# Restructured matmul order and waits of the weight-fold phase on the tensor engine

A Trainium2 kernel in raw Bass, reviewed for correctness before it was run.

## The reference

~~~python
import numpy as np
import jax
import jax.numpy as jnp
def _softmax(x, axis=-1):
    return jax.nn.softmax(x, axis=axis)
def _gelu(x):
    return jax.nn.gelu(x, approximate=True)
def _silu(x):
    return jax.nn.silu(x)
def _sigmoid(x):
    return jax.nn.sigmoid(x)
def _layernorm(x, axis=-1, eps=1e-05):
    m = jnp.mean(x, axis=axis, keepdims=True)
    v = jnp.var(x, axis=axis, keepdims=True)
    return (x - m) / jnp.sqrt(v + eps)
def _scatter_add(tgt, idx, src, axis=0):
    return tgt.at[idx].add(src)
def _segment_sum(src, seg, n):
    return jax.ops.segment_sum(src, seg, n)
kernel_name = 'mk_adaln_ffn_d1_seqx_r8_17c719'
def setup_inputs(seed: int=0):
    np.random.seed(seed)
    _w = jnp.asarray
    def _rec_inputs():
        import jax
        import jax.numpy as jnp
        _rk = jax.random.key(seed)
        x = -0.000125 + 0.9999 * jax.random.normal(jax.random.fold_in(_rk, 1), (32, 32, 512), jnp.float32)
        _lenS = 32 - jax.random.randint(jax.random.fold_in(_rk, 7), (32,), 0, max(1, 32 // 4) + 1, jnp.int32)
        _lenS2 = 32 - jax.random.randint(jax.random.fold_in(_rk, 8), (32,), 0, max(1, 32 // 4) + 1, jnp.int32)
        itok_B_0_7 = jax.random.randint(jax.random.fold_in(_rk, 11), (32,), 0, 8, jnp.int32)
        return (x, itok_B_0_7)
    x, itok_B_0_7 = _rec_inputs()
    def _L0_cond_setup():
        import jax, jax.numpy as jnp
        import numpy as np
        TOP_K = 2
        LANG_BIAS = 5.0
        SCALING = 32.0 / 16.0
        LANGUAGE_PAD_ID = -1
        key = jax.random.key(seed)
        ks = jax.random.split(key, 6)
        B, T, D, O, E, R = (4, 256, 512, 512, 8, 16)
        x = jax.random.normal(ks[0], (B, T, D), dtype=jnp.float32)
        language_ids = jax.random.randint(ks[1], (B,), 0, E).astype(jnp.int64)
        W = jax.random.normal(ks[2], (O, D), dtype=jnp.float32) * (1.0 / np.sqrt(D))
        Wr = jax.random.normal(ks[3], (E, D), dtype=jnp.float32) * (1.0 / np.sqrt(D))
        A = jax.random.normal(ks[4], (E, R, D), dtype=jnp.float32) * (1.0 / np.sqrt(D))
        Bm = jax.random.normal(ks[5], (O, R), dtype=jnp.float32) * 0.0
        Bm = jnp.broadcast_to(Bm, (E, O, R)) + jax.random.normal(ks[5], (E, O, R), dtype=jnp.float32) * 0.02
        return {'x': x, 'language_ids': language_ids, 'W': W, 'Wr': Wr, 'A': A, 'B': Bm}
    _L0_cond_all = _L0_cond_setup()
    _L0_cond_in = {k: v for k, v in _L0_cond_all.items() if k in ('W', 'Wr', 'A', 'B')}
    del _L0_cond_all
    def _L0_ffn_setup():
        import jax, jax.numpy as jnp
        import numpy as np
        C_CLAMP = 0.5
        EPS = 1e-06
        key = jax.random.key(seed)
        ks = jax.random.split(key, 6)
        B_, S, D, O, R, E = (4, 256, 512, 512, 16, 8)
        x = jax.random.normal(ks[0], (B_, S, D), dtype=jnp.float32)
        W = jax.random.normal(ks[1], (O, D), dtype=jnp.float32) * (1.0 / np.sqrt(D))
        b = jax.random.normal(ks[2], (O,), dtype=jnp.float32) * 0.01
        A = jax.random.normal(ks[3], (E, D, R), dtype=jnp.float32) * (1.0 / np.sqrt(D))
        Bm = jax.random.normal(ks[4], (E, R, O), dtype=jnp.float32) * (1.0 / np.sqrt(R))
        p_scores = jax.random.uniform(ks[5], (E,), dtype=jnp.float32)
        return {'x': x, 'W': W, 'b': b, 'A': A, 'B': Bm, 'p_scores': p_scores}
    _L0_ffn_all = _L0_ffn_setup()
    _L0_ffn_in = {k: v for k, v in _L0_ffn_all.items() if k in ('W', 'b', 'A', 'B', 'p_scores')}
    del _L0_ffn_all
    return {'x': x, 'itok_B_0_7': itok_B_0_7, 'L0_cond_W': _L0_cond_in['W'], 'L0_cond_Wr': _L0_cond_in['Wr'], 'L0_cond_A': _L0_cond_in['A'], 'L0_cond_B': _L0_cond_in['B'], 'L0_ffn_W': _L0_ffn_in['W'], 'L0_ffn_b': _L0_ffn_in['b'], 'L0_ffn_A': _L0_ffn_in['A'], 'L0_ffn_B': _L0_ffn_in['B'], 'L0_ffn_p_scores': _L0_ffn_in['p_scores']}
def reference(x, itok_B_0_7, L0_cond_W, L0_cond_Wr, L0_cond_A, L0_cond_B, L0_ffn_W, L0_ffn_b, L0_ffn_A, L0_ffn_B, L0_ffn_p_scores):
    import jax
    import jax.numpy as jnp
    def _L0_cond_ref(x, language_ids, W, Wr, A, B):
        import jax, jax.numpy as jnp
        import numpy as np
        TOP_K = 2
        LANG_BIAS = 5.0
        SCALING = 32.0 / 16.0
        LANGUAGE_PAD_ID = -1
        base = jnp.einsum('btd,od->bto', x, W)
        E = Wr.shape[0]
        logits = jnp.einsum('btd,ed->bte', x.astype(jnp.float32), Wr.astype(jnp.float32))
        expert_targets = language_ids
        valid = expert_targets >= 0
        tgt = jnp.where(valid, expert_targets, 0)
        bias = jax.nn.one_hot(tgt, E, dtype=logits.dtype) * LANG_BIAS
        bias = jnp.where(valid[:, None], bias, 0.0)
        logits = logits + bias[:, None, :]
        topw, topi = jax.lax.top_k(logits, TOP_K)
        weights = jax.nn.softmax(topw, axis=-1)
        gates = jnp.sum(jax.nn.one_hot(topi, E, dtype=weights.dtype) * weights[..., None], axis=-2)
        gates = gates.astype(x.dtype)
        h = jnp.einsum('btd,erd->bter', x, A)
        lora_out = jnp.einsum('bter,bte,eor->bto', h, gates, B)
        return base + SCALING * lora_out
    def _L0_ffn_ref(x, W, b, A, B, p_scores):
        import jax, jax.numpy as jnp
        import numpy as np
        C_CLAMP = 0.5
        EPS = 1e-06
        z = jnp.einsum('bsd,od->bso', x, W) + b
        u = jnp.einsum('bsd,edr->ebsr', x, A)
        m = jnp.einsum('ebsr,ero,e->bso', u, B, p_scores)
        norm_z = jnp.linalg.norm(z, axis=-1, keepdims=True)
        norm_m = jnp.linalg.norm(m, axis=-1, keepdims=True)
        gamma = jnp.minimum(C_CLAMP * norm_z / (norm_m + EPS), 1.0)
        return z + gamma * m
    x = x + _L0_ffn_ref(_L0_cond_ref(x, itok_B_0_7, L0_cond_W, L0_cond_Wr, L0_cond_A, L0_cond_B), L0_ffn_W, L0_ffn_b, L0_ffn_A, L0_ffn_B, L0_ffn_p_scores)
    return x
_drawn_inputs = setup_inputs
def setup_inputs(seed=0):
    import zlib
    import numpy as np
    out = dict(_drawn_inputs(seed))
    spreads = {}
    factors = {'L0_cond_Wr': 5.04, 'L0_ffn_b': 8.0}
    for name, (base, spread) in spreads.items():
        noise = np.random.default_rng([zlib.crc32(name.encode()), seed]).standard_normal(out[name].shape)
        drawn = base * np.exp(spread * noise) if base else spread * noise
        out[name] = jnp.asarray(drawn.astype(out[name].dtype))
    for name, factor in factors.items():
        out[name] = (out[name] * factor).astype(out[name].dtype)
    return out
~~~

## The kernel before

This version passed the check below.

~~~python
from contextlib import ExitStack
import concourse.bass as bass
import concourse.mybir as mybir
ALU = mybir.AluOpType
ACT = mybir.ActivationFunctionType
AX_X = mybir.AxisListType.X
F32 = mybir.dt.float32
BF16 = mybir.dt.bfloat16
F32R = mybir.dt.float32r
I32 = mybir.dt.int32
U32 = mybir.dt.uint32
P = 128
LANG_BIAS = 5.0
SCALING = 32.0 / 16.0
C_CLAMP = 0.5
EPS = 1e-6
def lora_ffn_kernel(nc: bass.Bass, x_tok, xa_0, x_1, w_fold, ffn_B, ffn_b, p_rows, lang, out):
    T, D = x_tok.shape
    ER, O = ffn_B.shape
    KC = D // P
    FC = KC + 1
    W = D + ER
    NT = T // P
    HT = NT // 2
    HALF = HT * P
    HL = xa_0.shape[2] - HALF
    E = HL - ER
    R = ER // E
    assert D == O == HALF == 512 and ER == P and FC * P == W
    HI, LO = 0, 1
    PRODUCTS = ((HI, HI), (HI, LO), (LO, HI))
    PIECES = [(0, 0, 512, 0, 0), (0, 512, 128, 1, 0), (1, 0, 384, 1, 128), (1, 384, 256, 2, 0),
              (2, 0, 256, 2, 256), (2, 256, 384, 3, 0), (3, 0, 384, 4, 0), (3, 384, 256, 5, 0),
              (4, 0, 256, 5, 256), (4, 256, 384, 6, 0)]
    assert sum(p[2] for p in PIECES) == FC * W
    HL_BANK = (4, 0)
    M_BANKS = (0, 1)
    Z_BANKS = (4, 5, 6)
    GT_BANK = (7, 2)
    U_BANK = (7, 3)
    M_SUM_BANKS = PIECES[-1][3] + 1
    def in_bank(bank):
        return [p for p in PIECES if p[3] == bank]
    def banks_of_block(b):
        return max(p[3] for p in PIECES if p[0] == b) + 1
    SPLITS = ["x0 0 first", "x0 0 rest", "x0 1", "x0 2", "x0 3", "out 0", "in 0", "out 1", "in 1", "out 2", "in 2", "out 3", "in 3",
              "x1", "B"]
    SIDES = {"in": slice(0, W), "out": slice(W, 2 * W)}
    LAST_COLS = (slice(0, O // 2), slice(O // 2, O))
    FIRST, REST = slice(0, HL + P), slice(HL + P, HL + HALF)
    def split_no(name):
        return SPLITS.index(name) + 1
    with ExitStack() as ctx:
        def sb(name, shape, dt):
            return ctx.enter_context(nc.sbuf_tensor(name, shape, dt))
        def sem(name):
            return ctx.enter_context(nc.semaphore(name))
        xa_f = sb("xa_f", [P, KC, HL + HALF], F32)
        x1_f = sb("x1_f", [P, KC, HALF], F32)
        fold_f = sb("fold_f", [P, KC, 2 * W], F32)
        B_f = sb("B_f", [P, O], F32)
        x_out = sb("x_out", [P, NT, D], F32)
        bias_b = sb("bias_b", [P, O], F32)
        p_col = sb("p_col", [P, 1], F32)
        lang_i = sb("lang_i", [P, NT], I32)
        xa = sb("xa", [P, KC, 2, HL + HALF], F32R)
        x1 = sb("x1", [P, 2, KC, HALF], F32R)
        fold = sb("fold", [P, KC, 2, 2 * W], F32R)
        pB_f = sb("pB_f", [P, O], F32)
        pB = sb("pB", [P, 2, O], F32R)
        M = sb("M", [P, FC, 2, W], F32R)
        gt = sb("gt", [P, 2, 2, HALF], F32R)
        u = sb("u", [P, 2, 2, HALF], F32R)
        idle = sb("idle", [P, 512], BF16)
        ident = sb("ident", [P, P], F32)
        experts = sb("experts", [P, E], F32)
        lang_hit = sb("lang_hit", [P, NT, E], F32)
        lang_bias = sb("lang_bias", [P, NT, E], F32)
        hl_part = sb("hl_part", [P, NT, HL], F32)
        hl = sb("hl", [P, NT, HL], F32)
        logits = sb("logits", [P, NT, E], F32)
        top8 = sb("top8", [P, NT, 8], F32)
        top8_at = sb("top8_at", [P, NT, 8], U32)
        top_at = sb("top_at", [P, NT, 2], F32)
        margin = sb("margin", [P, NT], F32)
        e_margin = sb("e_margin", [P, NT], F32)
        half_den = sb("half_den", [P, NT], F32)
        weight = sb("weight", [P, NT, 2], F32)
        chosen = sb("chosen", [P, NT, 2, E], F32)
        chosen_w = sb("chosen_w", [P, NT, 2, E], F32)
        gates = sb("gates", [P, NT, E], F32)
        gated = sb("gated", [P, NT, ER], F32)
        z_b = sb("z_b", [P, 3, O], F32)
        square = fold_f[:, 0:2, 0:O]
        norm2 = sb("norm2", [P, NT, 2], F32)
        norm = sb("norm", [P, NT, 2], F32)
        m_den = sb("m_den", [P, NT], F32)
        m_inv = sb("m_inv", [P, NT], F32)
        gamma = sb("gamma", [P, NT], F32)
        ps = ctx.enter_context(nc.psum_tensor("ps", [P, 8, 512], F32))
        xa_first_in = sem("xa_first_in")
        xa_in = [sem(f"xa_in{k}") for k in range(KC)]
        out0_in = sem("out0_in")
        fold_in = [sem(f"fold_in{k}") for k in range(KC)]
        x1_in = sem("x1_in")
        xt_in = [sem(f"xt_in{h}") for h in range(2)]
        B_in = sem("B_in")
        bias_in = sem("bias_in")
        p_in = sem("p_in")
        lang_in = sem("lang_in")
        hi_done = sem("hi_done")
        lo_done = sem("lo_done")
        pB_done = sem("pB_done")
        idle_zeroed = sem("idle_zeroed")
        zeroed = sem("zeroed")
        ident_done = sem("ident_done")
        experts_done = sem("experts_done")
        M_summed = sem("M_summed")
        M_hi_done = sem("M_hi_done")
        M_lo_done = sem("M_lo_done")
        hl_done = sem("hl_done")
        hl_part_done = sem("hl_part_done")
        hl_summed = sem("hl_summed")
        gate_step = sem("gate_step")
        margin_done = sem("margin_done")
        exp_done = sem("exp_done")
        gated_done = sem("gated_done")
        gt_done = sem("gt_done")
        gt_hi_done = sem("gt_hi_done")
        gt_lo_done = sem("gt_lo_done")
        u_done = sem("u_done")
        u_hi_done = sem("u_hi_done")
        u_lo_done = sem("u_lo_done")
        z_done = sem("z_done")
        m_done = sem("m_done")
        zb_done = sem("zb_done")
        z_squared = sem("z_squared")
        m_squared = sem("m_squared")
        norm_done = sem("norm_done")
        gamma_step = sem("gamma_step")
        xz_done = sem("xz_done")
        out_done = sem("out_done")
        stored = sem("stored")
        block = ctx.enter_context(nc.Block())
        @block.sync
        def _(sp):
            sp.dma_start(xa_f[:, 0, FIRST], xa_0[0][:, FIRST]).then_inc(xa_first_in, 16)
            sp.dma_start(xa_f[:, 0, REST], xa_0[0][:, REST]).then_inc(xa_in[0], 16)
            for k in range(1, KC):
                sp.dma_start(xa_f[:, k, :], xa_0[k]).then_inc(xa_in[k], 16)
            sp.dma_start(fold_f[:, 0, SIDES["out"]], w_fold[0][:, SIDES["out"]]).then_inc(out0_in, 16)
            sp.dma_start(fold_f[:, 0, SIDES["in"]], w_fold[0][:, SIDES["in"]]).then_inc(fold_in[0], 16)
            for k in range(1, KC):
                sp.dma_start(fold_f[:, k, :], w_fold[k]).then_inc(fold_in[k], 16)
            sp.dma_start(x1_f[:], x_1).then_inc(x1_in, 16)
            sp.dma_start(B_f[:], ffn_B).then_inc(B_in, 16)
            sp.dma_start(bias_b[:], ffn_b.partition_broadcast(P)).then_inc(bias_in, 16)
            x_rows = x_tok.rearrange("(t p) d -> p t d", p=P)
            for h in range(2):
                tiles = slice(h * HT, (h + 1) * HT)
                sp.dma_start(x_out[:, tiles, :], x_rows[:, tiles, :]).then_inc(xt_in[h], 16)
            for t in range(NT - 1):
                sp.wait_ge(out_done, t + 1)
                sp.dma_start(out[t * P:(t + 1) * P, :], x_out[:, t, :]).then_inc(stored, 16)
            for n, cols in enumerate(LAST_COLS):
                sp.wait_ge(out_done, NT + n)
                sp.dma_start(out[T - P:T, cols], x_out[:, NT - 1, cols]).then_inc(stored, 16)
            sp.wait_ge(stored, 16 * (NT - 1 + len(LAST_COLS)))
        @block.gpsimd
        def _(pool):
            pool.dma_start(lang_i[:], lang).then_inc(lang_in, 16)
            pool.dma_start(p_col[:], p_rows).then_inc(p_in, 16)
            pool.memset(ident[:], 0.0).then_inc(zeroed, 1)
            pool.iota(experts[:], pattern=[[1, E]], base=0, channel_multiplier=0,
                      allow_small_or_imprecise_dtypes=True).then_inc(experts_done, 1)
            pool.wait_ge(zeroed, 1)
            pool.affine_select(out=ident[:], in_=ident[:], compare_op=ALU.not_equal, fill=1.0, base=0,
                               pattern=[[-1, P]], channel_multiplier=1).then_inc(ident_done, 1)
            for t in range(NT):
                if t % HT == 0:
                    pool.wait_ge(xt_in[t // HT], 16)
                pool.wait_ge(zb_done, t + 1)
                pool.tensor_tensor(x_out[:, t, :], x_out[:, t, :], z_b[:, t % 3, :], ALU.add).then_inc(xz_done, 1)
        @block.scalar
        def _(act):
            def split_hi(hi, raw, landed):
                act.wait_ge(landed, 16)
                act.activation(hi, raw, ACT.Copy).then_inc(hi_done, 1)
            def hl_high_low(half):
                act.wait_ge(hl_done, half + 1)
                act.activation(hl_part[:, half * HT:(half + 1) * HT, :], ps[:, HL_BANK[half]:HL_BANK[half] + HT, HL:2 * HL],
                               ACT.Copy).then_inc(hl_part_done, 1)
            def exp_margin(half):
                act.wait_ge(margin_done, half + 1)
                tiles = slice(half * HT, (half + 1) * HT)
                act.activation(e_margin[:, tiles], margin[:, tiles], ACT.Exp).then_inc(exp_done, 1)
            def M_high(bank):
                act.wait_ge(M_summed, bank + 1)
                for b, c, w, _, at in in_bank(bank):
                    i = act.activation(M[:, b, HI, c:c + w], ps[:, bank, at:at + w], ACT.Copy)
                i.then_inc(M_hi_done, 1)
            def gated_high(half):
                act.wait_ge(gt_done, half + 1)
                act.activation(gt[:, half, HI, :], ps[:, GT_BANK[half], :], ACT.Copy).then_inc(gt_hi_done, 1)
            def u_high(half):
                act.wait_ge(u_done, half + 1)
                act.activation(u[:, half, HI, :], ps[:, U_BANK[half], :], ACT.Copy).then_inc(u_hi_done, 1)
            def square_z(t):
                act.wait_ge(zb_done, t + 1)
                if t >= 1:
                    act.wait_ge(z_squared, t)
                act.activation(square[:, 0, :], z_b[:, t % 3, :], ACT.Square,
                               accum_out=norm2[:, t, 0:1]).then_inc(z_squared, 1)
            def square_m(t):
                act.wait_ge(m_done, t + 1)
                if t >= 1:
                    act.wait_ge(m_squared, t)
                act.activation(square[:, 1, :], ps[:, M_BANKS[t % 2], :], ACT.Square,
                               accum_out=norm2[:, t, 1:2]).then_inc(m_squared, 1)
                act.wait_ge(z_squared, t + 1)
                act.wait_ge(m_squared, t + 1)
                act.activation(norm[:, t, :], norm2[:, t, :], ACT.Sqrt).then_inc(norm_done, 1)
            split_hi(xa[:, 0, HI, FIRST], xa_f[:, 0, FIRST], xa_first_in)
            split_hi(xa[:, 0, HI, REST], xa_f[:, 0, REST], xa_in[0])
            for k in range(1, KC):
                split_hi(xa[:, k, HI, :], xa_f[:, k, :], xa_in[k])
            for k in range(KC):
                for side in ("out", "in"):
                    cols = SIDES[side]
                    split_hi(fold[:, k, HI, cols], fold_f[:, k, cols], out0_in if (side, k) == ("out", 0) else fold_in[k])
                if k == 0:
                    hl_high_low(0)
            exp_margin(0)
            split_hi(x1[:, HI], x1_f[:], x1_in)
            act.wait_ge(p_in, 16)
            act.wait_ge(B_in, 16)
            act.activation(pB_f[:], B_f[:], ACT.Copy, scale=p_col[:, 0:1]).then_inc(pB_done, 1)
            act.wait_ge(pB_done, 1)
            act.activation(pB[:, HI, :], pB_f[:], ACT.Copy).then_inc(hi_done, 1)
            gated_high(0)
            for bank in range(M_SUM_BANKS):
                M_high(bank)
            hl_high_low(1)
            exp_margin(1)
            square_z(0)
            u_high(0)
            square_z(1)
            square_m(0)
            square_z(2)
            square_m(1)
            gated_high(1)
            square_z(3)
            square_m(2)
            square_z(4)
            square_m(3)
            u_high(1)
            square_z(5)
            square_m(4)
            square_m(5)
            square_z(6)
            square_m(6)
            square_m(7)
        @block.vector
        def _(dve):
            steps = {gate_step: 0, gamma_step: 0}
            def step(s, instruction):
                steps[s] += 1
                instruction.then_inc(s, 1)
                dve.wait_ge(s, steps[s])
            def split_lo(name, lo, raw, hi):
                dve.wait_ge(hi_done, split_no(name))
                dve.tensor_tensor(lo, raw, hi.bitcast(F32), ALU.subtract).then_inc(lo_done, 1)
            def language_bias():
                dve.wait_ge(lang_in, 16)
                dve.wait_ge(experts_done, 1)
                ids = lang_i[:].unsqueeze(2).broadcast_to([P, NT, E])
                nums = experts[:].unsqueeze(1).broadcast_to([P, NT, E])
                step(gate_step, dve.tensor_tensor(lang_hit[:], ids, nums, ALU.is_equal))
                step(gate_step, dve.tensor_scalar(lang_bias[:], lang_hit[:], LANG_BIAS, None, ALU.mult))
            def hl_sum(half):
                tiles = slice(half * HT, (half + 1) * HT)
                dve.wait_ge(hl_part_done, half + 1)
                dve.tensor_tensor(hl[:, tiles, :], ps[:, HL_BANK[half]:HL_BANK[half] + HT, 0:HL], hl_part[:, tiles, :],
                                  ALU.add).then_inc(hl_summed, 1)
            def gate_half(half):
                tiles = slice(half * HT, (half + 1) * HT)
                dve.wait_ge(hl_summed, half + 1)
                step(gate_step, dve.tensor_tensor(logits[:, tiles, :], hl[:, tiles, ER:HL], lang_bias[:, tiles, :],
                                                  ALU.add))
                for t in range(half * HT, (half + 1) * HT):
                    i = dve.max(top8[:, t, :], logits[:, t, :])
                step(gate_step, i)
                dve.tensor_tensor(margin[:, tiles], top8[:, tiles, 1], top8[:, tiles, 0],
                                  ALU.subtract).then_inc(margin_done, 1)
                for t in range(half * HT, (half + 1) * HT):
                    i = dve.max_index(top8_at[:, t, :], top8[:, t, :], logits[:, t, :])
                step(gate_step, i)
                step(gate_step, dve.tensor_copy(top_at[:, tiles, :], top8_at[:, tiles, 0:2]))
                nums = experts[:].unsqueeze(1).unsqueeze(1).broadcast_to([P, HT, 2, E])
                at = top_at[:, tiles, :].unsqueeze(3).broadcast_to([P, HT, 2, E])
                step(gate_step, dve.tensor_tensor(chosen[:, tiles], nums, at, ALU.is_equal))
                dve.wait_ge(exp_done, half + 1)
                step(gate_step, dve.tensor_scalar(half_den[:, tiles], e_margin[:, tiles], 1.0, 1.0 / SCALING,
                                                  ALU.add, ALU.mult))
                step(gate_step, dve.reciprocal(weight[:, tiles, 0], half_den[:, tiles]))
                step(gate_step, dve.tensor_tensor(weight[:, tiles, 1], e_margin[:, tiles], weight[:, tiles, 0],
                                                  ALU.mult))
                wb = weight[:, tiles, :].unsqueeze(3).broadcast_to([P, HT, 2, E])
                step(gate_step, dve.tensor_tensor(chosen_w[:, tiles], chosen[:, tiles], wb, ALU.mult))
                step(gate_step, dve.tensor_tensor(gates[:, tiles, :], chosen_w[:, tiles, 0, :],
                                                  chosen_w[:, tiles, 1, :], ALU.add))
                dve.tensor_tensor(gated[:, tiles, :].rearrange("p t (e r) -> p t e r", e=E),
                                  hl[:, tiles, 0:ER].rearrange("p t (e r) -> p t e r", e=E),
                                  gates[:, tiles, :].unsqueeze(3).broadcast_to([P, HT, E, R]),
                                  ALU.mult).then_inc(gated_done, 1)
            def M_low(bank):
                dve.wait_ge(M_hi_done, bank + 1)
                for b, c, w, _, at in in_bank(bank):
                    i = dve.tensor_tensor(M[:, b, LO, c:c + w], ps[:, bank, at:at + w],
                                          M[:, b, HI, c:c + w].bitcast(F32), ALU.subtract)
                i.then_inc(M_lo_done, 1)
            def gated_low(half):
                dve.wait_ge(gt_hi_done, half + 1)
                dve.tensor_tensor(gt[:, half, LO, :], ps[:, GT_BANK[half], :], gt[:, half, HI, :].bitcast(F32),
                                  ALU.subtract).then_inc(gt_lo_done, 1)
            def u_low(half):
                dve.wait_ge(u_hi_done, half + 1)
                dve.tensor_tensor(u[:, half, LO, :], ps[:, U_BANK[half], :], u[:, half, HI, :].bitcast(F32),
                                  ALU.subtract).then_inc(u_lo_done, 1)
            def add_bias(t):
                dve.wait_ge(z_done, t + 1)
                if t == 0:
                    dve.wait_ge(bias_in, 16)
                if t >= 3:
                    dve.wait_ge(z_squared, t - 2)
                    dve.wait_ge(xz_done, t - 2)
                dve.tensor_tensor(z_b[:, t % 3, :], ps[:, Z_BANKS[t % 3], :], bias_b[:], ALU.add).then_inc(zb_done, 1)
            def finish(t):
                dve.wait_ge(norm_done, t + 1)
                step(gamma_step, dve.tensor_scalar(m_den[:, t:t + 1], norm[:, t, 1:2], EPS, 1.0 / C_CLAMP,
                                                   ALU.add, ALU.mult))
                step(gamma_step, dve.reciprocal(m_inv[:, t:t + 1], m_den[:, t:t + 1]))
                step(gamma_step, dve.tensor_scalar(gamma[:, t:t + 1], norm[:, t, 0:1], m_inv[:, t:t + 1], 1.0,
                                                   ALU.mult, ALU.min))
                dve.wait_ge(xz_done, t + 1)
                for cols in LAST_COLS if t == NT - 1 else (slice(0, O),):
                    dve.scalar_tensor_tensor(out=x_out[:, t, cols], in0=ps[:, M_BANKS[t % 2], cols],
                                             scalar=gamma[:, t:t + 1], in1=x_out[:, t, cols],
                                             op0=ALU.mult, op1=ALU.add).then_inc(out_done, 1)
            dve.memset(idle[:], 0.0).then_inc(idle_zeroed, 1)
            split_lo("x0 0 first", xa[:, 0, LO, FIRST], xa_f[:, 0, FIRST], xa[:, 0, HI, FIRST])
            split_lo("x0 0 rest", xa[:, 0, LO, REST], xa_f[:, 0, REST], xa[:, 0, HI, REST])
            for k in range(1, KC):
                split_lo(f"x0 {k}", xa[:, k, LO, :], xa_f[:, k, :], xa[:, k, HI, :])
            for k in range(KC):
                for side in ("out", "in"):
                    cols = SIDES[side]
                    split_lo(f"{side} {k}", fold[:, k, LO, cols], fold_f[:, k, cols], fold[:, k, HI, cols])
                if k == 0:
                    hl_sum(0)
            language_bias()
            gate_half(0)
            split_lo("x1", x1[:, LO], x1_f[:], x1[:, HI])
            split_lo("B", pB[:, LO, :], pB_f[:], pB[:, HI, :])
            gated_low(0)
            for bank in range(M_SUM_BANKS):
                M_low(bank)
            hl_sum(1)
            gate_half(1)
            add_bias(0)
            u_low(0)
            add_bias(1)
            finish(0)
            add_bias(2)
            finish(1)
            gated_low(1)
            add_bias(3)
            finish(2)
            add_bias(4)
            finish(3)
            u_low(1)
            add_bias(5)
            finish(4)
            finish(5)
            add_bias(6)
            finish(6)
            add_bias(7)
            dve.wait_ge(zb_done, NT)
            dve.tensor_tensor_reduce(out=square[:, 0, :], in0=z_b[:, (NT - 1) % 3, :], in1=z_b[:, (NT - 1) % 3, :],
                                     scale=1.0, scalar=0.0, op0=ALU.mult, op1=ALU.add,
                                     accum_out=norm2[:, NT - 1, 0:1]).then_inc(z_squared, 1)
            finish(7)
        @block.tensor
        def _(pe):
            def x_part(half, part, k, cols):
                return xa[:, k, part, HL + cols.start:HL + cols.stop] if half == 0 else x1[:, part, k, cols]
            def tile_cols(t):
                return slice(t % HT * P, (t % HT + 1) * P)
            def h_and_logits(half, k, t):
                bank = HL_BANK[half] + t % HT
                pe.matmul(ps[:, bank, 0:2 * HL].rearrange("p (s c) -> p s c", s=2),
                          x_part(half, HI, k, tile_cols(t)), xa[:, k, :, 0:HL],
                          start=(k == 0), stop=False, skip_group_check=True)
                return pe.matmul(ps[:, bank, 0:HL], x_part(half, LO, k, tile_cols(t)),
                                 xa[:, k, HI, 0:HL],
                                 start=False, stop=(k == KC - 1), skip_group_check=True)
            def fold_chunk(k):
                order = [(n, i, j) for n in range(len(PIECES)) for i, j in PRODUCTS]
                if k == 0:
                    order = [(n, HI, j) for n in (0, 1) for j in (HI, LO)] + [(0, LO, HI), (1, LO, HI)] + order[6:]
                waited = set()
                for n, i, j in order:
                    b, c, w, bank, at = PIECES[n]
                    for s, name in ((hi_done, "in"), *[(lo_done, "out")] * (j == LO), *[(lo_done, "in")] * (i == LO)):
                        if (s, name) not in waited:
                            pe.wait_ge(s, split_no(f"{name} {k}"))
                            waited.add((s, name))
                    first = k == 0 and (i, j) == (HI, HI)
                    if first and bank >= HL_BANK[0]:
                        pe.wait_ge(hl_summed, 1)
                    last = k == KC - 1 and (i, j) == PRODUCTS[-1]
                    mm = pe.matmul(ps[:, bank, at:at + w], fold[:, k, i, b * P:(b + 1) * P],
                                   fold[:, k, j, W + c:W + c + w], start=first and at == 0, stop=last,
                                   skip_group_check=True)
                    if last and PIECES[n] == in_bank(bank)[-1]:
                        mm.then_inc(M_summed, 1)
            def transpose_gated(half):
                pe.wait_ge(gated_done, half + 1)
                for t in range(half * HT, (half + 1) * HT):
                    mm = pe.transpose(ps[:, GT_BANK[half], tile_cols(t)], gated[:, t, :], ident[:])
                mm.then_inc(gt_done, 1)
            def z_tile(t):
                bank, half = Z_BANKS[t % 3], t // HT
                if t >= 3:
                    pe.wait_ge(zb_done, t - 2)
                else:
                    pe.wait_ge(M_lo_done, bank + 1)
                for k in range(FC):
                    if t == 0:
                        pe.wait_ge(M_lo_done, banks_of_block(k))
                    if k == KC:
                        pe.wait_ge(gt_lo_done, half + 1)
                    for i, j in PRODUCTS:
                        lhs = x_part(half, i, k, tile_cols(t)) if k < KC else gt[:, half, i, tile_cols(t)]
                        mm = pe.matmul(ps[:, bank, :], lhs, M[:, k, j, 0:O],
                                       start=(k == 0 and (i, j) == PRODUCTS[0]),
                                       stop=(k == KC and (i, j) == PRODUCTS[-1]))
                mm.then_inc(z_done, 1)
            def u_half(half):
                for k in range(FC):
                    if k == (0 if half == 0 else KC):
                        pe.wait_ge(gt_lo_done, half + 1)
                    for i, j in PRODUCTS:
                        rhs = x_part(half, j, k, slice(0, HALF)) if k < KC else gt[:, half, j, :]
                        mm = pe.matmul(ps[:, U_BANK[half], :], M[:, k, i, O:W], rhs,
                                       start=(k == 0 and (i, j) == PRODUCTS[0]),
                                       stop=(k == KC and (i, j) == PRODUCTS[-1]))
                mm.then_inc(u_done, 1)
            def m_tile(t):
                half = t // HT
                if t % HT == 0:
                    pe.wait_ge(u_lo_done, half + 1)
                if t == 0:
                    pe.wait_ge(lo_done, split_no("B"))
                    pe.wait_ge(hl_summed, 2)
                if t >= 2:
                    pe.wait_ge(out_done, t - 1)
                for i, j in PRODUCTS:
                    mm = pe.matmul(ps[:, M_BANKS[t % 2], :], u[:, half, i, tile_cols(t)], pB[:, j, :],
                                   start=((i, j) == PRODUCTS[0]), stop=((i, j) == PRODUCTS[-1]))
                mm.then_inc(m_done, 1)
            def keep_busy(times):
                for _ in range(times):
                    pe.matmul(ps[:, 0, :], idle[:, 0:P], idle[:], start=True, stop=True)
            pe.wait_ge(idle_zeroed, 1)
            keep_busy(7)
            for k in range(KC):
                pe.wait_ge(lo_done, split_no(f"x0 {k}" if k else "x0 0 first"))
                for t in range(HT):
                    if (k, t) == (0, 1):
                        keep_busy(1)
                        pe.wait_ge(lo_done, split_no("x0 0 rest"))
                    mm = h_and_logits(0, k, t)
            mm.then_inc(hl_done, 1)
            fold_chunk(0)
            fold_chunk(1)
            fold_chunk(2)
            pe.wait_ge(ident_done, 1)
            transpose_gated(0)
            fold_chunk(3)
            pe.wait_ge(lo_done, split_no("x1"))
            for t in range(HT, NT):
                pe.wait_ge(M_lo_done, HL_BANK[1] + t % HT + 1)
                for k in range(KC):
                    mm = h_and_logits(1, k, t)
            mm.then_inc(hl_done, 1)
            z_tile(0)
            u_half(0)
            z_tile(1)
            m_tile(0)
            z_tile(2)
            m_tile(1)
            transpose_gated(1)
            z_tile(3)
            m_tile(2)
            z_tile(4)
            m_tile(3)
            u_half(1)
            z_tile(5)
            m_tile(4)
            m_tile(5)
            z_tile(6)
            m_tile(6)
            z_tile(7)
            m_tile(7)
def kernel(x, itok_B_0_7, L0_cond_W, L0_cond_Wr, L0_cond_A, L0_cond_B, L0_ffn_W, L0_ffn_b, L0_ffn_A, L0_ffn_B,
           L0_ffn_p_scores):
    import numpy as np
    import concourse.bacc as bacc
    from concourse.bass_utils import run_bass_kernel_spmd
    x, W, Wr, A, B, V, b, C, G, p = (np.asarray(a) for a in (
        x, L0_cond_W, L0_cond_Wr, L0_cond_A, L0_cond_B, L0_ffn_W, L0_ffn_b, L0_ffn_A, L0_ffn_B, L0_ffn_p_scores))
    lang = np.asarray(itok_B_0_7)
    O, D = W.shape
    E, R, _ = A.shape
    T = x.shape[0] * x.shape[1]
    KC, HALF = D // P, T // 2
    x_tok = x.reshape(T, D)
    x_feat = x_tok.reshape(2, HALF, KC, P).transpose(0, 2, 3, 1)
    w_fold = np.concatenate([W, B.transpose(1, 0, 2).reshape(O, E * R), V.T, C.transpose(1, 0, 2).reshape(O, E * R)],
                            axis=1).reshape(KC, P, -1)
    a_route = np.concatenate([A.reshape(E * R, D).T, Wr.T], axis=1).reshape(KC, P, -1)
    xa_0 = np.concatenate([a_route, x_feat[0]], axis=2)
    arrays = {
        "x_tok": x_tok, "xa_0": xa_0, "x_1": x_feat[1].transpose(1, 0, 2), "w_fold": w_fold,
        "ffn_B": G.reshape(E * R, O), "ffn_b": b, "p_rows": np.repeat(p, R).reshape(P, 1),
        "lang": np.repeat(lang, x.shape[1]).reshape(T // P, P).T,
    }
    arrays = {name: np.ascontiguousarray(a) for name, a in arrays.items()}
    nc = bacc.Bacc("TRN2", target_bir_lowering=False, num_devices=1)
    args = [nc.dram_tensor(name, a.shape, mybir.dt.from_np(a.dtype), kind="ExternalInput").ap()
            for name, a in arrays.items()]
    out = nc.dram_tensor("out", (T, D), mybir.dt.float32, kind="ExternalOutput").ap()
    lora_ffn_kernel(nc, *args, out)
    r = run_bass_kernel_spmd(nc, [arrays], core_ids=[0])
    return r.results[0]["out"].reshape(x.shape)
~~~

## The change

The fold phase multiplies the two weight matrices, each split into high and low float32r parts, and accumulates ten column pieces over four chunks in PSUM banks 0 to 6. The rewrite takes the issue of one product out into `fold_product` and states the order and the three waits of a chunk openly, in place of a generated list and a set of waits already made. Every chunk now uses the order that only chunk 0 had: the four products of the first two pieces that need only the high "in" side run before the wait for its low part. This gives the tensor engine more work while the vector engine finishes each low split.

~~~diff
--- before.py
+++ after.py
@@ -403,28 +403,31 @@
                           start=(k == 0), stop=False, skip_group_check=True)
                 return pe.matmul(ps[:, bank, 0:HL], x_part(half, LO, k, tile_cols(t)),
                                  xa[:, k, HI, 0:HL],
                                  start=False, stop=(k == KC - 1), skip_group_check=True)
+            def fold_product(k, n, i, j):
+                b, c, w, bank, at = PIECES[n]
+                first, last = k == 0 and (i, j) == PRODUCTS[0], k == KC - 1 and (i, j) == PRODUCTS[-1]
+                if first and bank >= HL_BANK[0]:
+                    pe.wait_ge(hl_summed, 1)
+                mm = pe.matmul(ps[:, bank, at:at + w], fold[:, k, i, b * P:(b + 1) * P],
+                               fold[:, k, j, W + c:W + c + w], start=first and at == 0, stop=last,
+                               skip_group_check=True)
+                if last and PIECES[n] == in_bank(bank)[-1]:
+                    mm.then_inc(M_summed, 1)
             def fold_chunk(k):
-                order = [(n, i, j) for n in range(len(PIECES)) for i, j in PRODUCTS]
-                if k == 0:
-                    order = [(n, HI, j) for n in (0, 1) for j in (HI, LO)] + [(0, LO, HI), (1, LO, HI)] + order[6:]
-                waited = set()
-                for n, i, j in order:
-                    b, c, w, bank, at = PIECES[n]
-                    for s, name in ((hi_done, "in"), *[(lo_done, "out")] * (j == LO), *[(lo_done, "in")] * (i == LO)):
-                        if (s, name) not in waited:
-                            pe.wait_ge(s, split_no(f"{name} {k}"))
-                            waited.add((s, name))
-                    first = k == 0 and (i, j) == (HI, HI)
-                    if first and bank >= HL_BANK[0]:
-                        pe.wait_ge(hl_summed, 1)
-                    last = k == KC - 1 and (i, j) == PRODUCTS[-1]
-                    mm = pe.matmul(ps[:, bank, at:at + w], fold[:, k, i, b * P:(b + 1) * P],
-                                   fold[:, k, j, W + c:W + c + w], start=first and at == 0, stop=last,
-                                   skip_group_check=True)
-                    if last and PIECES[n] == in_bank(bank)[-1]:
-                        mm.then_inc(M_summed, 1)
+                pe.wait_ge(hi_done, split_no(f"in {k}"))
+                fold_product(k, 0, HI, HI)
+                pe.wait_ge(lo_done, split_no(f"out {k}"))
+                fold_product(k, 0, HI, LO)
+                fold_product(k, 1, HI, HI)
+                fold_product(k, 1, HI, LO)
+                pe.wait_ge(lo_done, split_no(f"in {k}"))
+                fold_product(k, 0, LO, HI)
+                fold_product(k, 1, LO, HI)
+                for n in range(2, len(PIECES)):
+                    for i, j in PRODUCTS:
+                        fold_product(k, n, i, j)
             def transpose_gated(half):
                 pe.wait_ge(gated_done, half + 1)
                 for t in range(half * HT, (half + 1) * HT):
                     mm = pe.transpose(ps[:, GT_BANK[half], tile_cols(t)], gated[:, t, :], ident[:])
~~~

## The check

The check is the build for the chip, then a run in the instruction-level simulator with its race detector on. The run must end, and the outputs must be finite and agree with the reference within bounds. The ways it can end:

A. it passes
B. a data race: two accesses to the same memory (SBUF, PSUM or DRAM) that nothing orders, a PSUM bank conflict among them
C. a semaphore race: a wait that different increments can meet, or an increment or clear that is not ordered with a wait and can change what the wait sees
D. deadlock or hang: instructions wait on each other for ever, whether the build finds the cycle, the simulator stops, or the run times out
E. NaN or inf turns up in an output or on the way
F. wrong values: finite, but they differ from the reference by more than the check allows
G. a read of memory that was never written or still holds another tile's data, or an access out of bounds
H. the build refuses the kernel: no space, an operand or instruction that the hardware rules do not allow, or a check of the builder such as low-precision accumulation
I. the chip stops the program with an error

## The review, before the run

Only the PE stream inside `fold_chunk` changes. The ACT, DVE, Pool and SP streams, the buffers and all other PE phases are as in the version that passed.

**Operands against waits.** The stationary operand `fold[:, k, i, b * P:(b + 1) * P]` is on the "in" side, and the moving operand `fold[:, k, j, W + c:W + c + w]` is on the "out" side.
- (HI, HI) needs both high parts. ACT splits "out" before "in", so `pe.wait_ge(hi_done, split_no(f"in {k}"))` covers both.
- (HI, LO) needs the low "out" part. `pe.wait_ge(lo_done, split_no(f"out {k}"))` stands before the first such product.
- (LO, HI) needs the low "in" part. Its wait stands before `fold_product(k, 0, LO, HI)`.
- The loop over pieces 2 to 9 follows all three waits.

The counts for k = 0 are 7, 6 and 7, and for k = 3 they are 13, 12 and 13. `hi_done` has one incrementing engine, ACT, and `lo_done` has one, DVE. Both increment in `SPLITS` order, so no other increment can meet a wait early.

**Completeness.** Six products for pieces 0 and 1, plus 8 × 3 for pieces 2 to 9, make 30 per chunk, as before. Chunk 0 has exactly its old order. In chunks 1 to 3 only (0, LO, HI) moves, behind two products of piece 1.

**Start flags and shared banks.** This place deserves the least trust, because banks 1, 2 and 5 each hold two pieces. The Trainium skill's PSUM page says a first-of-group matmul clears the written bits of the whole bank, and a later matmul without that flag overwrites where the bit is clear.
- `start=first and at == 0` fires only at k = 0, on (HI, HI), for the piece at offset 0.
- In bank 1, piece 1 starts. Piece 2, at offset 128, comes after all three products of piece 1 and overwrites clear columns.
- Piece 3 precedes piece 4 in bank 2, and piece 7 precedes piece 8 in bank 5.
- Pieces 0 and 1, now interleaved in every chunk, lie in banks 0 and 1, so neither can clear the other's bits.
- The line `first, last = ..., ...` parses as two boolean expressions and gives the old meanings.

**Release to the readers.** `M_summed` must reach bank + 1 only when that bank is complete. At k = 3, (0, LO, HI) signals bank 0. Piece 1 is not the last piece in bank 1, so it does not signal. Piece 2 signals bank 1, and the remaining banks follow in order. That makes seven increments for `M_SUM_BANKS` = 7. No fold matmul writes bank 0 after its signal, so ACT's `M_high(0)` cannot meet a PE write there. The next writer of bank 0 is the second routing half, behind `M_lo_done`.

**Banks 4 to 6 at k = 0.** They held the routing sums of the first half. `if first and bank >= HL_BANK[0]: pe.wait_ge(hl_summed, 1)` still precedes the first write of each piece there.

**Deadlock.** The waits are the same three, in the same order. DVE's early `hl_sum(0)` depends on `hl_done`, which PE raises before the first fold chunk, and on ACT's copy. The low splits of chunks 1 to 3 depend only on ACT and the loads. No cycle arises.

**Numerics.** The products of each PSUM element keep their order (HI, HI), (HI, LO), (LO, HI) within each chunk, so the sums are the same in exact order.

**Build and bounds.** Shapes, slices, dtypes and `skip_group_check=True` are unchanged. Every name in `fold_product` is defined in an enclosing scope. Piece indices run from 0 to 9. Each piece stays in one bank, because the largest `at + w` is 512.

Chances: A 97%, B 0.7%, C 0.4%, D 0.5%, E 0.2%, F 0.6%, G 0.2%, H 0.3%, I 0.1%.

Forecast: A

## The result

The version passed the check.

## Why

The change alters one thing in the executed program: in chunks 1 to 3, the (LO, HI) product of piece 0 and its wait now come after two products of piece 1. Chunk 0 runs the order that the earlier version already passed with. Each later chunk has the same 30 products as before.

**Reading only finished splits.** Three waits guard the operands: `pe.wait_ge(hi_done, split_no(f"in {k}"))`, then `lo_done` for "out", then `lo_done` for "in". For k = 0 they ask for 7, 6 and 7, and for k = 3 for 13, 12 and 13. ACT alone raises `hi_done` and DVE alone raises `lo_done`, both in `SPLITS` order, so the "in" count also covers "out". The two products of piece 1 that now precede the last wait take the stationary operand from the high part, so they need nothing that this wait protects. Had `fold_product(k, 0, LO, HI)` been placed above the last wait, PE could have read low columns that DVE had not yet written (not run).

**Start flags.** `start=first and at == 0` fires once per bank, at k = 0. Piece 1 opens bank 1, and piece 2, at column 128, comes later and finds its bits clear. The interleaved pair, pieces 0 and 1, sits in banks 0 and 1, so the pair shares no bank. Without `at == 0`, piece 2's start would have cleared piece 1's bits. Piece 1's first product in chunk 1 would then have overwritten its chunk 0 sum (not run).

**Handing banks to ACT.** `M_high(bank)` waits for `M_summed` to reach bank + 1, so the increments must come in bank order. At k = 3, (0, LO, HI) is the last write to bank 0 and signals. The following (1, LO, HI) writes bank 1 and does not signal, because the last entry of `in_bank(1)` is piece 2. Banks 1 to 6 follow in order, seven increments in all. If piece 2 had joined the interleaved group and ended before piece 0, its increment could have released `M_high(0)` while PE still had to add to bank 0 (not run).

**Banks that held routing sums.** `if first and bank >= HL_BANK[0]: pe.wait_ge(hl_summed, 1)` moved into `fold_product` unchanged. It runs before the first write of pieces 6 to 9, in banks 4 to 6. DVE raises `hl_summed` after ACT's copy and its own read, so both readers are done. Losing that line in the refactoring would have let PE overwrite those sums while they were still needed (not run).

**Progress and values.** The waits of a chunk keep their order, and the splits they wait for do not depend on the chunk being issued. Every PSUM element receives its products in the same sequence as before, so its sum is unchanged.

What the evidence does not settle is the benefit: no timing of either version is shown.

## On a chip

The pass does not show whether the longer stretch of work before the last wait saves any time on a chip, and no chip run is shown. The Trainium skill's PSUM page says that a wrong clear of written bits gives wrong numbers with no error, so on a chip too only a comparison with a reference would confirm the accumulation; the code gives reason to expect it to hold, since in the fold phase each bank has one start that precedes the other writes there.

## The review in hindsight

The review forecast A, and the run agrees. The deciding step was to reduce the rewrite to its true difference: "Chunk 0 has exactly its old order. In chunks 1 to 3 only (0, LO, HI) moves, behind two products of piece 1." After that, only a few questions were left: whether the moved product still follows its wait, whether the reordered pair shares a bank, and whether the bank signals still come in order. The review answered these with the split counts, the piece table and the order of `M_summed` at k = 3. It also gave most suspicion to the banks shared by two pieces, where a start flag in the wrong place would give wrong values. No real flaw stands out.

## What to carry to other kernels

When a generated issue order is replaced by an explicit one, list the old and the new sequence for every trip, waits included, and begin the review at the positions that differ. For each moved matmul, check that the wait for its operands still precedes it, that where interleaved groups share a bank and its quadrants their one start still comes before every other group there, and that bank signals still rise in the order the reader counts them. The Trainium skill's PSUM page states that a start clears the bits of the whole bank on the quadrants written, so for interleaved pieces check whether they share a bank and its quadrants, and if they do, that the single start there is issued before every other piece there and that the pieces use disjoint columns.
